# A change to a kernel

A Trainium2 kernel in raw Bass. Each change is traced through the code before it is run; then its result is given, and at the end why.

## The inputs

From the reference program:

~~~python
kernel_name = 'mk_prb_d2_jaxref_r8_5e99e5'
~~~

The reference program's inputs, by name, type and shape:

~~~text
L0_attn_x: float32 [8, 1024, 128]
L0_attn_g1: float32 [128]
L0_attn_b1: float32 [128]
L0_attn_Wqkv_a: float32 [128, 384]
L0_attn_bqkv_a: float32 [384]
L0_attn_Wp_a: float32 [128, 128]
L0_attn_bp_a: float32 [128]
L0_attn_Wqkv_s: float32 [128, 384]
L0_attn_bqkv_s: float32 [384]
L0_attn_Wo_s: float32 [128, 128]
L0_attn_bo_s: float32 [128]
L0_attn_Wo: float32 [128, 128]
L0_attn_bo: float32 [128]
L0_attn_gm: float32 [128]
L0_attn_bm: float32 [128]
L0_attn_W1: float32 [128, 512]
L0_attn_b1m: float32 [512]
L0_attn_W2: float32 [512, 128]
L0_attn_b2m: float32 [128]
L0_ffn_router_w: float32 [128, 8]
L0_ffn_router_b: float32 [8]
L0_ffn_w1: float32 [8, 128, 256]
L0_ffn_b1: float32 [8, 256]
L0_ffn_w2: float32 [8, 256, 128]
L0_ffn_b2: float32 [8, 128]
L1_attn_Wg_w: float32 [128, 128]
L1_attn_Wg_b: float32 [128]
L1_attn_Wr_w: float32 [128, 128]
L1_attn_Wr_b: float32 [128]
L1_attn_Wk_w: float32 [128, 128]
L1_attn_Wk_b: float32 [128]
L1_attn_Wv_w: float32 [128, 128]
L1_attn_Wv_b: float32 [128]
L1_attn_Wo_w: float32 [128, 128]
L1_attn_Wo_b: float32 [128]
L1_attn_mg: float32 [128]
L1_attn_mr: float32 [128]
L1_attn_mk: float32 [128]
L1_attn_mv: float32 [128]
L1_attn_w: float32 [16, 8]
L1_attn_u: float32 [16, 8]
L1_ffn_router_w: float32 [8, 128]
L1_ffn_w1: float32 [8, 128, 512]
L1_ffn_w2: float32 [8, 512, 128]
~~~

## The kernel

This version passes the check below. Parts that the changes do not touch are left out, as marked.

~~~python
from contextlib import ExitStack
import concourse.bass as bass
from concourse import mybir
ALU = mybir.AluOpType
ACT = mybir.ActivationFunctionType
F32 = mybir.dt.float32
BF16 = mybir.dt.bfloat16
U32 = mybir.dt.uint32
I32 = mybir.dt.int32
AX_X = mybir.AxisListType.X
P = 128
GT = 4
GC = GT * P
# ... lines 14 to 16 left out
ARENA = 18880
REG = 16384
def build(nc, I, out):
    B, L, D = I["L0_attn_x"].shape
    H = I["L1_attn_w"].shape[0]
    E = D // H
    TILES = B * L // P
    NG = TILES // GT
    EX = I["L0_ffn_w1"].shape[0]
    F0 = I["L0_ffn_w1"].shape[2]
    F1 = I["L1_ffn_w1"].shape[2]
    FM = I["L0_attn_W1"].shape[1]
    C0, C1, CM = F0 // P, F1 // P, FM // P
# ... lines 30 to 36 left out
    NT = 2 * TILES + EX
    XR = 8
    assert NT % XR == 0 and REG >= B * L + P * EX
    hT_d = nc.dram_tensor("hT_d", [NG, P, GC], F32, kind="Internal").ap()
    xs_d = [nc.dram_tensor(f"xs_d{i}", [EX * REG, D], F32, kind="Internal").ap() for i in range(2)]
# ... lines 42 to 44 left out
    with ExitStack() as ctx:
        def sb(name, shape, dt=F32):
            return ctx.enter_context(nc.sbuf_tensor(name, shape, dt))
        def sem(name):
            return ctx.enter_context(nc.semaphore(name))
        X = sb("X", [P, TILES, D])
# ... lines 51 to 54 left out
        cum = [sb(f"cum{i}", [P, (1 + i) * GT + 1, EX]) for i in range(2)]
        prod = sb("prod", [P, 2, 2 * GT, EX])
        dtmp = sb("dtmp", [P, 2, 2 * GT])
        ones = sb("ones", [P, P])
        ebase = sb("ebase", [P, EX])
# ... lines 60 to 84 left out
        fb1 = sb("fb1", [P, EX, C0])
# ... lines 86 to 97 left out
        big = [sb(f"big{i}", [P, H * GC // 2]) for i in range(4)]
# ... lines 99 to 118 left out
        arena = sb("arena", [P, ARENA])
        used = [0]
        def carve(*shape, dt=F32):
            n = 1
            for d in shape:
                n *= d
            w = n if dt == F32 else (n + 1) // 2
            a = arena[:, used[0]:used[0] + w]
            used[0] += w
            assert used[0] <= ARENA, used[0]
            if dt != F32:
                a = a.bitcast(dt)
            if len(shape) == 2:
                a = a.rearrange("p (a b) -> p a b", a=shape[0])
            if len(shape) == 3:
                a = a.rearrange("p (a b c) -> p a b c", a=shape[0], b=shape[1])
            return a
# ... lines 136 to 144 left out
        used[0] = 0
# ... lines 146 to 171 left out
        used[0] = 0
        xT = carve(L + 4)
        DF = carve(2, GC)
        MX = [big[2][:, i * 4 * GC:(i + 1) * 4 * GC].rearrange("p (c t) -> p c t", c=4) for i in range(2)]
        YN = [[big[3][:, (2 * i + q) * GC:(2 * i + q + 1) * GC].rearrange("p (j f) -> p j f", j=GT) for q in range(2)] for i in range(2)]
# ... lines 177 to 180 left out
        WK = carve(GC)
        RW = carve(GC)
        SQ = carve(GC)
# ... lines 184 to 210 stand in the diff
        assert used[0] <= ARENA, used
        ring = [ctx.enter_context(nc.psum_tensor(f"ring{i}", [P, 2, GC], F32)) for i in range(2)]
        psA = ctx.enter_context(nc.psum_tensor("psA", [P, GT, P], F32))
        psL = ctx.enter_context(nc.psum_tensor("psL", [P, GT, P], F32))
        psT = ctx.enter_context(nc.psum_tensor("psT", [P, GT, P], F32))
        psY = ctx.enter_context(nc.psum_tensor("psY", [P, GC], F32))
        SETUP = 5
        N_CONSTS = 43
        START = 64
        counters = []
        def counter(name):
            counters.append(sem(name))
            return counters[-1]
        class S:
            dturn = counter("dturn")
            dfree = counter("dfree")
            aturn = counter("aturn")
            afree = counter("afree")
# ... lines 229 to 234 left out
            hn = counter("hn")
# ... lines 236 to 266 left out
            ols = counter("ols")
# ... lines 268 to 301 left out
            facc = counter("facc")
            fact = counter("fact")
            fdown = counter("fdown")
            fup = counter("fup")
            rank = [counter("rank0"), counter("rank1")]
            dread = counter("dread")
            cum = [counter("cum0"), counter("cum1")]
            dest = [counter("dest0"), counter("dest1")]
# ... lines 310 to 315 stand in the diff
            tbl = counter("tbl")
            tab = counter("tab")
            ytab = counter("ytab")
            gath = [sem(f"gath{i}") for i in range(4)]
            comb = counter("comb")
            xs = [counter(f"xs{i}") for i in range(8)]
            ys = [counter("ys0"), counter("ys1")]
            xtp = counter("xtp")
            xt = counter("xt")
            wu = counter("wu")
            wd = counter("wd")
            mup = counter("mup")
            mact = counter("mact")
            mdn = counter("mdn")
            my = counter("my")
            hT_out = [counter("hT_out0"), counter("hT_out1")]
            sent = [counter("sent0"), counter("sent1")]
            fx = [counter("fx0"), counter("fx1")]
# ... lines 334 to 346 left out
            waits_alone = sem("waits_alone")
            ffnw = [sem("ffnw0"), sem("ffnw1")]
        def h_e(ap):
            return ap.rearrange("p (h e) -> p h e", e=E)
        N2 = NG // 2
# ... lines 352 to 358 left out
        def first(t):
# ... lines 360 to 372 left out
        dturn, aturn = {}, {}
        for g in PERIODS:
            for j in range(GT):
                for q in range(8):
# ... lines 377 to 383 left out
                    if 0 <= t - 1 < TILES and q in (4, 6):
                        dturn["lo"[q // 2 - 2], t - 1] = len(dturn)
                    if preps(g):
                        if at == (0, 7) or at == (1, 1):
                            aturn["p", n, j] = len(aturn)
                        if at >= (1, 3) and at <= (1, 6):
                            aturn["p", n, q - 1] = len(aturn)
                        if at == (1, 2) or at >= (1, 7) and at <= (2, 2):
                            dturn["p", n, 8 * j + q - 10] = len(dturn)
                        if at == (3, 0):
# ... lines 394 to 399 stand in the diff
        W1 = big[3][:, EX * DW:EX * DW + FM].rearrange("p (c f) -> p c f", c=CM)
# ... lines 401 to 430 stand in the diff
                    m = T.matmul(ring[i][:, c, :], W1[:, 2 * i + c, :], fx[par], start=True, stop=True)
                m.then_inc(S.fup, 1)
            def down(g, par):
                pe.wait_ge(S.fact, 4 * g + 4 + START)
                pe.wait_ge(S.facc, g - 1 + START)
                for j in range(GT):
                    for c in range(CM):
                        T.matmul(psO[par][:, j, :], HS[par][:, c, j * P:(j + 1) * P], W2[:, c, :], start=(c == 0), stop=False)
                    m = T.matmul(psO[par][:, j, :], ones_row[:, :], b2m_row[:, :], start=False, stop=True)
                m.then_inc(S.fdown, 1)
# ... lines 441 to 453 left out
        def mlp_act(act):
            V = nc.scalar
            with act.Fori(0, N2) as b:
                for par in range(2):
                    g = 2 * b + par
                    act.wait_ge(S.fdown, g - 1 + START)
                    for i in range(2):
                        act.wait_ge(S.fup, 2 * g + i + 1 + START)
                        for c in range(2):
                            V.activation(HS[par][:, 2 * i + c, :], ring[i][:, c, :], ACT.Gelu, bias=b1m[:, 2 * i + c:2 * i + c + 1])\
                                .then_inc(S.fact, 1)
# ... lines 465 to 476 stand in the diff
            base = (tiles + 1) * n + START
            c = cum[layer]
            if layer == 0 and n > 0:
                pool.wait_ge(S.dturn, dturn["r", n - 1] + 1 + START)
            if layer == 1:
                pool.wait_ge(S.rank[1], n + START)
            pool.sem_inc(S.waits_alone, 1)
            V.tensor_copy(c[:, 0, :], c[:, tiles, :]).then_inc(S.cum[layer], 1)
            pool.wait_ge(S.rt1 if layer else S.rt0, osum_at)
            pool.sem_inc(S.waits_alone, 1)
# ... lines 487 to 496 left out
        def destinations(dve, layer, n, o, read):
            V = nc.vector
            tiles = (1 + layer) * GT
            base = 4 * n + START
# ... lines 501 to 505 left out
        def destinations_end(dve, layer, n):
            V = nc.vector
            tiles = (1 + layer) * GT
            base = 4 * n + START
# ... lines 510 to 517 left out
        def scatter(pool, layer, n, slot, src):
# ... lines 519 to 521 left out
            for k in range(2):
                for j in range(tiles):
                    nc.gpsimd.indirect_dma_start(out=xs_d[layer][:, :],
                                                 out_offset=bass.IndirectOffsetOnAxis(ap=didx[layer][slot][:, k, j:j + 1], axis=0),
                                                 in_=src(j), in_offset=None).then_inc(S.scat[layer][slot], 16)
        def clear_ends(pool, layer):
            pool.wait_ge(S.zero, 2 * layer + 2 + START)
            pool.sem_inc(S.waits_alone, 1)
            for e in range(EX):
                nc.gpsimd.indirect_dma_start(out=xs_d[layer][:, :], out_offset=bass.IndirectOffsetOnAxis(ap=zidx[:, e:e + 1], axis=0),
                                             in_=prod[:, :, :, :].rearrange("p a b c -> p (a b c)"), in_offset=None).then_inc(S.zeros, 16)
        def totals(pe, layer, bank):
            T = nc.tensor
            n = (NG, B)[layer]
# ... lines 536 to 587 stand in the diff
                sp.wait_ge(S.scat[layer][q], 16 * TILES)
# ... lines 589 to 609 stand in the diff
        def moe_pool(pool, layer):
            V = nc.gpsimd
            first = NT * layer
# ... lines 613 to 630 stand in the diff
            early(0, 0, 0)
            early(1, 1, 0)
            middle(0, 0)
# ... lines 634 to 647 stand in the diff
            first = NT * layer
            chunks = CH[layer]
            def turn(i, s, k):
                pe.wait_ge(S.xs[s], 16 * (NT // XR * layer + k + 1) + START)
                pe.wait_ge(S.xt, first + i - 1 + START)
                T.transpose(ring[1][:, s % 2, 0:P], XB[:, s, :], ident[:, :]).then_inc(S.xtp, 1)
            def up(i, s):
                pe.wait_ge(S.xt, first + i + 1 + START)
# ... lines 656 to 689 stand in the diff
            def features(i, s, k):
                dve.wait_ge(S.xtp, first + i + 1 + START)
                dve.wait_ge(S.mup, first + i - 1 + START)
                V.tensor_copy(XTm[s % 2], ring[1][:, s % 2, 0:P]).then_inc(S.xt, 1)
            def result(i, s, k):
                dve.wait_ge(S.mdn, first + i + 1 + START)
# ... lines 696 to 702 stand in the diff
                pass
            moe_steps(dve, features, nothing, result)
# ... lines 705 to 716 stand in the diff
            for k in range(2):
                if k == 1:
                    dve.wait_ge(S.comb, 8 * (NG * layer + n) + 4 + START)
                for j in range(GT):
                    t = GT * n + j
                    V.scalar_tensor_tensor(out=X[:, t, :], in0=src[:, k, j, :], scalar=wk[layer][:, t, k:k + 1], in1=X[:, t, :],
                                           op0=ALU.mult, op1=ALU.add).then_inc(S.comb, 1)
        def tail_sp(sp):
            for n in range(NG):
                sp.wait_ge(S.comb, 8 * (NG + n + 1) + START)
                sp.sem_inc(S.waits_alone, 1)
                sp.dma_start(out_d[n], X[:, n * GT:(n + 1) * GT, :]).then_inc(S.out, 16)
            sp.wait_ge(S.out, 16 * NG)
        def tail_pool(pool):
# ... lines 731 to 743 stand in the diff
        def mixer_order(prologue, batch):
# ... lines 745 to 750 stand in the diff
                pool.wait_ge(S.lnc, 12 * n + 8 + START)
                pool.sem_inc(S.waits_alone, 1)
                V.tensor_scalar(rstd, mv[:, :, 1], EPS, 1.0, ALU.add, ALU.mult).then_inc(S.lnc_rstd, 1)
                pool.wait_ge(S.lnc_rstd, 2 * n + 1 + START)
                pool.sem_inc(S.waits_alone, 1)
                V.tensor_tensor(rstd, rstd, half[:, :], ALU.pow).then_inc(S.lnc_rstd, 1)
            def differences(b):
                pool.wait_ge(S.xT, 2 * b + 2 + START)
                pool.sem_inc(S.waits_alone, 1)
                pool.wait_ge(S.xT0, b + 1 + START)
                pool.sem_inc(S.waits_alone, 1)
                for q in range(2):
                    V.tensor_tensor(DF[:, q, :], xT[:, 1 + q * GC:1 + (q + 1) * GC], xT[:, q * GC:(q + 1) * GC], ALU.subtract)\
                        .then_inc(S.diff, 1)
            def gate(n, q):
                pool.wait_ge(S.cs, n + 1 + START)
                pool.sem_inc(S.waits_alone, 1)
                pool.wait_ge(S.rs, n + 2 - q + START)
                pool.sem_inc(S.waits_alone, 1)
# ... lines 770 to 802 stand in the diff
        def mixer_act(act):
            V = nc.scalar
            def features(n, q):
# ... lines 806 to 808 left out
                if q == 1:
                    act.wait_ge(S.xT, n + 1 + START)
                    V.activation(xT[:, 0:1], xT[:, L:L + 1], ACT.Copy).then_inc(S.xT0, 1)
# ... lines 812 to 844 left out
                V.activation(RS, RS, ACT.Exp, scale=-0.5).then_inc(S.rs, 2)
            mixer_order(prologue, batch)
# ... lines 847 to 853 stand in the diff
                    V.bn_stats(st6[:, j, :], X[:, bass.ds(n * GT + j, 1), :].rearrange("p a d -> p (a d)")).then_inc(S.lnc, 1)
                dve.wait_ge(S.lnc, 12 * n + 4 + START)
                dve.sem_inc(S.waits_alone, 1)
# ... lines 857 to 896 left out
            def add(n):
                dve.wait_ge(S.mo, n + 1 + START)
                xg = X[:, bass.ds(n * GT, GT), :]
# ... lines 900 to 906 left out
            def batch(b, follows, more):
# ... lines 908 to 928 left out
                destinations(dve, 1, b, psY[:, 160:160 + 2 * GT * EX], S.dread)
                dve.wait_ge(S.dread, b + 1 + START)
                destinations_end(dve, 1, b)
                centred(n + 1, 1)
# ... lines 933 to 939 stand in the diff
            T = nc.tensor
            def features(n, q):
# ... lines 942 to 984 left out
            def batch(b, follows, more):
# ... lines 986 to 998 left out
                rank_of(pe, 1, b, psY[:, 160:160 + 2 * GT * EX]).then_inc(S.rank[1], 1)
                centre(n + 1)
                if more:
                    router(n + 2, 0, b + 1)
# ... lines 1003 to 1048 stand in the diff
            pass
        def state_of(t):
            b, r = divmod(t, 2 * GT)
# ... lines 1052 to 1055 left out
        def _(sp):
            def load(dst, src, scattered=False):
                sp.dma_start(dst, src, allow_slow_non_contiguous=scattered).then_inc(S.loaded, 16)
                n_load[0] += 16
# ... lines 1060 to 1092 left out
            def stack(n, pair):
                s, par = n % 3, n % 2
# ... lines 1095 to 1103 left out
                row = 0
# ... lines 1105 to 1121 left out
            def hidden_store(n):
                sp.wait_ge(S.hT, n + 1 + START)
                sp.dma_start(hT_d[n], hT).then_inc(S.hT_out[n % 2], 16)
            def first_weights():
                sp.wait_ge(S.aturn, aturn["s", TILES - GT, 7] + 1 + START)
                sp.dma_start(w_up[0][:, :, 0:F0], I["L0_ffn_w1"].rearrange("e d f -> d e f")).then_inc(S.ffnw[0], 16)
                for c in range(C0):
# ... lines 1129 to 1136 stand in the diff
                    sp.dma_start(X[:, n * GT:(n + 1) * GT, :], xr_d[n]).then_inc(S.xload, 16)
            tokens(0)
            for g in PERIODS:
                if g > 0:
                    residual_load(g - 1)
                if g + 3 < NG:
# ... lines 1143 to 1148 stand in the diff
                    stack(g + 2, 0)
                if g == NG - 1:
                    residuals(0, NG - 2)
# ... lines 1152 to 1157 left out
            residuals(NG - 2, NG)
            sp_rest(sp)
        @block.gpsimd
        def _(pool):
            V = nc.gpsimd
            done = 0
# ... lines 1164 to 1211 left out
            def norm(n):
                base = 6 * n + START
# ... lines 1214 to 1284 left out
            def dispatch(n, i):
# ... lines 1286 to 1290 left out
                nc.gpsimd.indirect_dma_start(out=xs_d[0][:, :], out_offset=bass.IndirectOffsetOnAxis(ap=didx[0][n % 2][:, k, j:j + 1], axis=0),
                                             in_=XN[n % 4][:, j, :], in_offset=None).then_inc(S.scat[0][n % 2], 16)
            def select(t, q):
                w = PB[q % 4]
                pool.wait_ge(S.afree, aturn["s", t, q] + 1 + START)
                if first(t):
                    own = w.rearrange("p a b c -> p (a b c)")[:, 0:2 * P].rearrange("p (a c) -> p a c", a=2)
                else:
                    own = w[:, :, 1, :]
                    V.affine_select(out=w[:, :, 0, :], in_=w[:, :, 0, :], compare_op=ALU.is_gt, fill=0.0, base=0, pattern=[[0, 2], [-1, P]],
# ... lines 1301 to 1306 stand in the diff
                    t = GT * g + j
                    for q in range(8):
                        at = j, q
                        if attends(g) and q % 2 == 0 and q > 0:
# ... lines 1311 to 1316 stand in the diff
                            if at == (0, 3):
                                norm(n)
# ... lines 1319 to 1358 left out
        def _(act):
# ... lines 1360 to 1377 left out
            def bank(*key):
                act.wait_ge(S.aturn, aturn[key] + 1 + START)
                return ring[1][:, aturn[key] % 2, :]
# ... lines 1381 to 1489 left out
        def route_start(eng, steps, read, read_at, n, logits, layer):
            V = nc.vector
            tiles = (1 + layer) * GT
            base = (13 + 2 * tiles) * n + START
# ... lines 1494 to 1499 left out
        def route_sum(eng, steps, exps, n, layer):
            V = nc.vector
            tiles = (1 + layer) * GT
            base = (13 + 2 * tiles) * n + START
# ... lines 1504 to 1510 left out
        def route_top(eng, steps, n, layer):
            V = nc.vector
            tiles = (1 + layer) * GT
            base = (13 + 2 * tiles) * n + START
# ... lines 1515 to 1552 left out
        def _(dve):
# ... lines 1554 to 1580 left out
            def bank(*key):
                dve.wait_ge(S.dturn, dturn[key] + 1 + START)
                return ring[0][:, dturn[key] % 2, :]
# ... lines 1584 to 1684 left out
            for g in PERIODS:
                n = g + 2
                for j in range(GT):
                    t = GT * g + j
                    for q in range(8):
# ... lines 1690 to 1710 left out
                        if preps(g):
# ... lines 1712 to 1740 left out
                                route_weights(dve, S.rt0, n, 0)
                            if at == (3, 0):
# ... lines 1743 to 1748 stand in the diff
            T = nc.tensor
            pe.wait_ge(S.loaded, n_load[0])
            pe.wait_ge(S.consts, N_CONSTS)
            for i in range(8):
                m = T.transpose(ring[i // 4][:, 0, :].rearrange("p (a b) -> p a b", a=GT)[:, i % 4, :], wsq[:, i, :], ident[:, :])
            m.then_inc(S.wT, 1)
            T.transpose(psY[:, 0:EX], rw1r[:, :], ident[0:EX, 0:EX])
# ... lines 1756 to 1770 left out
            def dbank(*key):
                pe.wait_ge(S.dfree, dturn[key] - 1 + START)
                return ring[0][:, dturn[key] % 2, :]
# ... lines 1774 to 1931 left out
            for g in PERIODS:
                n = g + 2
                for j in range(GT):
                    t = GT * g + j
                    for q in range(8):
# ... lines 1937 to 1968 left out
                        if preps(g):
# ... lines 1970 to 1978 left out
                                token_major(n, 8 * j + q - 15)
                            if at == (3, 0):
# ... lines 1981 to 1986 stand in the diff
    import numpy as _np
    import concourse.bacc as _bacc
# ... lines 1989 to 1991 left out
    arrays, I = {}, {}
    for name in inputs:
        a = _np.ascontiguousarray(inputs[name])
        arrays[f"in_{name}_dram"] = a
        I[name] = nc.dram_tensor(f"in_{name}_dram", a.shape, _mybir.dt.from_np(a.dtype), kind="ExternalInput").ap()
# ... lines 1997 to 2001 left out
~~~

## The check

Each version is built for the chip and then run in the instruction-level simulator with its race detector on. The run must end, and the outputs must be finite and agree with the reference within bounds. A version can fail by a data race, a semaphore race, a deadlock, NaN or inf, wrong values, a read of memory that it has not written, or a refusal by the build. The simulator fills memory that was never written with NaN and refuses most reads of bytes that still belong to an earlier tile.

## Change 1, to the kernel above

~~~diff
--- before.py
+++ after.py
@@ -184,27 +184,29 @@
         CS = carve(2, GC)
         RS = carve(2, GC)
         OT = carve(2, GC)
-        GB = [carve(2, GT, P) for _ in range(2)]
+        GB = [half_[:, i * 2 * GC:(i + 1) * 2 * GC].rearrange("p (k j f) -> p k j f", k=2, j=GT)
+              for half_, i in ((big[2], 0), (big[2], 1), (big[2], 2), (big[2], 3), (big[3], 2), (big[3], 3))]
         GL = [big[3][:, i * 2 * GC:(i + 1) * 2 * GC].rearrange("p (k j f) -> p k j f", k=2, j=GT) for i in range(4)]
         XB = DF.rearrange("p q (a t) -> p (q a) t", t=P)
         XTm = [carve(P) for _ in range(2)]
         HM = [carve(GC) for _ in range(2)]
-        WBU = [carve(GC) for _ in range(2)]
-        WBD = [carve(GC) for _ in range(2)]
+        WBU = [carve(GC) for _ in range(4)]
+        WBD = [carve(GC) for _ in range(4)]
         YB = [carve(2, P) for _ in range(2)]
-        i128 = carve(NT)
-        eidf = carve(NT)
-        xoff = carve(NT)
-        ttmp = carve(NT)
-        tab = carve(2 * NT).bitcast(I32).rearrange("p (a n) -> p a n", a=2)
-        ti = carve(EX).bitcast(I32)
-        szf = carve(EX)
-        last = carve(1)
-        gap = carve(EX)
-        cend = carve(EX)
-        yacc = carve(2, TILES)
-        ytmp = carve(2, TILES)
-        ytab = [carve(2 * TILES).bitcast(U32).rearrange("p (k t) -> p k t", k=2) for _ in range(2)]
+        def tables_at(place):
+            used[0] = place
+            a = {k: carve(NT) for k in ("i128", "eidf", "xoff", "ttmp")}
+            a["tab"] = carve(2 * NT).bitcast(I32).rearrange("p (a n) -> p a n", a=2)
+            a["ti"] = carve(EX).bitcast(I32)
+            a.update({k: carve(EX) for k in ("szf", "gap", "cend")})
+            a["last"] = carve(1)
+            a.update({k: carve(2, TILES) for k in ("yacc", "ytmp")})
+            a["ytab"] = carve(2 * TILES).bitcast(U32).rearrange("p (k t) -> p k t", k=2)
+            return a
+        TB = [tables_at(place) for place in (L + 4 + 12 * GC, used[0])]
+        MERGED = 3 * NG // 4
+        used[0] = ARENA - 2 * (TILES - GT * MERGED)
+        LATE = carve(2 * (TILES - GT * MERGED)).bitcast(U32).rearrange("p (k t) -> p k t", k=2)
         used[0] = L + 4 + 2 * GC
         fx = [carve(GC) for _ in range(2)]
         HS = [carve(4, GC) for _ in range(2)]
@@ -310,6 +312,9 @@
             scat = [[sem("scat00"), sem("scat01")], [sem("scat10"), sem("scat11")]]
             scattered = counter("scattered")
             total = counter("total")
+            tsize = counter("tsize")
+            fbias = sem("fbias")
+            ffnm = sem("ffnm")
             tabi = counter("tabi")
             zero = counter("zero")
             zeros = sem("zeros")
@@ -394,6 +399,8 @@
                             dturn["r", n] = len(dturn)
                     if maxes(g) and at == (3, 5):
                         aturn["m", g + 1] = len(aturn)
+                    if g == NG - 1 and at == (2, 0):
+                        dturn["z", 0] = len(dturn)
         UW, DW = F0 + C0, F0 + D
         w_up = [big[2][:, 0:EX * UW].rearrange("p (e f) -> p e f", e=EX), big[0][:, :].rearrange("p (e f) -> p e f", e=EX)]
         w_dn = [big[3][:, 0:EX * DW].rearrange("p (e f) -> p e f", e=EX), big[1][:, :].rearrange("p (e f) -> p e f", e=EX)]
@@ -401,30 +408,31 @@
         W2 = big[3][:, EX * DW + FM:EX * DW + 2 * FM].rearrange("p (c d) -> p c d", c=CM)
         psO = [psA, psL]
         CH = [C0, C1]
-        def mlp_sp(sp):
+        def mlp_load(sp, g, par):
+            sp.wait_ge(S.fup, 2 * (g - 1) + START)
+            sp.sem_inc(S.waits_alone, 1)
+            sp.dma_start(fx[par], hT_d[g]).then_inc(S.fx[par], 16)
+        def mlp_first(sp):
             for q in range(2):
                 sp.wait_ge(S.hT_out[q], 16 * N2 + START)
                 sp.sem_inc(S.waits_alone, 1)
                 sp.wait_ge(S.scat[0][q], 16 * TILES)
                 sp.sem_inc(S.waits_alone, 1)
-            def load(g, par):
-                sp.wait_ge(S.fup, 2 * (g - 1) + START)
-                sp.sem_inc(S.waits_alone, 1)
-                sp.dma_start(fx[par], hT_d[g]).then_inc(S.fx[par], 16)
-            load(0, 0)
-            load(1, 1)
+            mlp_load(sp, 0, 0)
+            mlp_load(sp, 1, 1)
+        def mlp_sp(sp):
             sp.dma_start(w_up[1], I["L1_ffn_w1"].rearrange("e d f -> d e f")).then_inc(S.ffnw[1], 16)
             sp.dma_start(w_dn[1].rearrange("p e (c d) -> p e c d", c=C1), I["L1_ffn_w2"].rearrange("e (c f) d -> f e c d", c=C1))\
                 .then_inc(S.ffnw[1], 16)
             with sp.Fori(1, N2) as b:
-                load(2 * b, 0)
-                load(2 * b + 1, 1)
+                mlp_load(sp, 2 * b, 0)
+                mlp_load(sp, 2 * b + 1, 1)
         def mlp_pe(pe):
             T = nc.tensor
-            pe.wait_ge(S.dfree, len(dturn) + START)
-            pe.wait_ge(S.afree, len(aturn) + START)
-            pe.wait_ge(S.ols, TILES + START)
-            pe.wait_ge(S.ffnw[0], 96)
+            pe.wait_ge(S.mact, 2 * NT + START)
+            pe.wait_ge(S.xt, NT + START)
+            pe.wait_ge(S.my, NT + START)
+            pe.wait_ge(S.ffnm, 32)
             def up(g, par, i):
                 pe.wait_ge(S.fact, 2 * (2 * g + i - 1) + START)
                 for c in range(2):
@@ -465,12 +473,14 @@
         def mlp_dve(dve):
             V = nc.vector
             dve.wait_ge(S.xload, 16 * NG + START)
-            with dve.Fori(0, N2) as b:
-                for par in range(2):
-                    g = 2 * b + par
-                    dve.wait_ge(S.fdown, g + 1 + START)
-                    xg = X[:, bass.ds(g * GT, GT), :]
-                    V.tensor_tensor(xg, psO[par][:, :, :], xg, ALU.add).then_inc(S.facc, 1)
+            for g in range(NG):
+                dve.wait_ge(S.fdown, g + 1 + START)
+                xg = X[:, g * GT:(g + 1) * GT, :]
+                V.tensor_tensor(xg, psO[g % 2][:, :, :], xg, ALU.add).then_inc(S.facc, 1)
+                for n in range(MERGED * g // NG, MERGED * (g + 1) // NG):
+                    dve.wait_ge(S.facc, n + 1 + START)
+                    combine(dve, 0, n, gathered(n), n % 4, n // 4 + 1)
+            dve.wait_ge(S.facc, NG + START)
         def cumulate(pool, layer, n, osum_at):
             V = nc.gpsimd
             tiles = (1 + layer) * GT
@@ -536,52 +546,69 @@
             tiles = (1 + layer) * GT
             pe.wait_ge(S.cum[layer], (tiles + 1) * n + START)
             pe.wait_ge(S.dest[layer], 4 * n + START)
-            T.matmul(bank[:, 0:EX], ones[:, :], cum[layer][:, tiles, :], start=True, stop=True).then_inc(S.total, 1)
-        TBL = 45
-        def tables(dve, layer, bank):
+            return T.matmul(bank[:, 0:EX], ones[:, :], cum[layer][:, tiles, :], start=True, stop=True)
+        TBL = 44
+        def tables_start(dve, layer, bank, read):
             V = nc.vector
-            at = [START + layer * TBL]
-            def step(m, sem=None):
-                m.then_inc(S.tbl, 1)
-                at[0] += 1
-            def done():
-                dve.wait_ge(S.tbl, at[0])
-            dve.wait_ge(S.total, layer + 1 + START)
+            a, at = TB[layer], START + layer * TBL
             V.memset(prod[:, :, :, :], 0.0).then_inc(S.zero, 1)
             V.tensor_scalar(zidx[:, :], bank[:, 0:EX], pcol[:, 0:1], None, ALU.add).then_inc(S.zero, 1)
-            step(V.tensor_scalar(last, bank[:, EX - 1:EX], 1.0, None, ALU.add))
-            step(V.scalar_tensor_tensor(out=ti, in0=bank[:, 0:EX], scalar=float(P - 1), in1=ebase[:, :], op0=ALU.add, op1=ALU.subtract))
-            done()
-            step(V.tensor_scalar(ti, ti, 7, 7, ALU.logical_shift_right, ALU.logical_shift_left))
-            done()
-            step(V.tensor_copy(szf, ti))
-            done()
-            step(V.tensor_tensor_scan(cend, ones[:, 0:EX], szf, 0.0, ALU.mult, ALU.add))
-            step(V.tensor_scalar(gap, szf, -1.0, float(REG), ALU.mult, ALU.add))
-            step(V.memset(eidf, 0.0))
-            step(V.tensor_copy(xoff, i128))
-            done()
-            for e in range(EX - 1):
-                step(V.tensor_scalar(ttmp, i128, cend[:, e:e + 1], gap[:, e:e + 1], ALU.is_ge, ALU.mult))
-                step(V.scalar_tensor_tensor(out=eidf, in0=i128, scalar=cend[:, e:e + 1], in1=eidf, op0=ALU.is_ge, op1=ALU.add))
-                done()
-                step(V.tensor_tensor(xoff, xoff, ttmp, ALU.add))
-                done()
-            step(V.tensor_scalar(tab[:, 0, :], xoff, last, None, ALU.min))
-            V.tensor_copy(tab[:, 1, :], eidf).then_inc(S.tab, 1)
-            done()
-            step(V.tensor_copy(yacc, dt[layer][:, :, :]))
-            done()
-            for e in range(1, EX):
-                step(V.scalar_tensor_tensor(out=ytmp, in0=dt[layer][:, :, :], scalar=float(e * REG),
-                                            in1=gap[:, e - 1:e].unsqueeze(2).to_broadcast([P, 2, TILES]), op0=ALU.is_ge, op1=ALU.mult))
-                done()
-                step(V.tensor_tensor(yacc, yacc, ytmp, ALU.subtract))
-                done()
-            V.tensor_copy(ytab[layer][:, :, :], yacc).then_inc(S.ytab, 1)
-            assert at[0] == START + (layer + 1) * TBL, at
-        def moe_sp(sp, layer):
-            first = NT * layer
+            V.tensor_scalar(a["last"], bank[:, EX - 1:EX], 1.0, None, ALU.add).then_inc(S.tbl, 1)
+            V.scalar_tensor_tensor(out=a["ti"], in0=bank[:, 0:EX], scalar=float(P - 1), in1=ebase[:, :], op0=ALU.add, op1=ALU.subtract)\
+                .then_inc(read, 1)
+            V.tensor_copy(a["xoff"], a["i128"]).then_inc(S.tbl, 1)
+            V.memset(a["eidf"], 0.0).then_inc(S.tbl, 1)
+        def tables_sizes(dve, layer):
+            V = nc.vector
+            a, at = TB[layer], START + layer * TBL + 3
+            V.tensor_scalar(a["ti"], a["ti"], 7, 7, ALU.logical_shift_right, ALU.logical_shift_left).then_inc(S.tbl, 1)
+            dve.wait_ge(S.tbl, at + 1)
+            V.tensor_copy(a["szf"], a["ti"]).then_inc(S.tbl, 1)
+            dve.wait_ge(S.tbl, at + 2)
+            V.tensor_tensor_scan(a["cend"], ones[:, 0:EX], a["szf"], 0.0, ALU.mult, ALU.add).then_inc(S.tbl, 1)
+            V.tensor_scalar(a["gap"], a["szf"], -1.0, float(REG), ALU.mult, ALU.add).then_inc(S.tbl, 1)
+        def tables_expert(dve, layer, e):
+            V = nc.vector
+            a, at = TB[layer], START + layer * TBL + 7 + 3 * e
+            dve.wait_ge(S.tbl, at)
+            V.tensor_scalar(a["ttmp"], a["i128"], a["cend"][:, e:e + 1], a["gap"][:, e:e + 1], ALU.is_ge, ALU.mult).then_inc(S.tbl, 1)
+            V.scalar_tensor_tensor(out=a["eidf"], in0=a["i128"], scalar=a["cend"][:, e:e + 1], in1=a["eidf"], op0=ALU.is_ge, op1=ALU.add)\
+                .then_inc(S.tbl, 1)
+            dve.wait_ge(S.tbl, at + 1)
+            V.tensor_tensor(a["xoff"], a["xoff"], a["ttmp"], ALU.add).then_inc(S.tbl, 1)
+        def tables_end(dve, layer):
+            V = nc.vector
+            a, at = TB[layer], START + layer * TBL + 28
+            dve.wait_ge(S.tbl, at)
+            V.tensor_scalar(a["tab"][:, 0, :], a["xoff"], a["last"], None, ALU.min).then_inc(S.tbl, 1)
+            V.tensor_copy(a["tab"][:, 1, :], a["eidf"]).then_inc(S.tab, 1)
+            V.tensor_copy(a["yacc"], dt[layer][:, :, :]).then_inc(S.tbl, 1)
+        def tables_rows(dve, layer, e):
+            V = nc.vector
+            a, at = TB[layer], START + layer * TBL + 30 + 2 * (e - 1)
+            dve.wait_ge(S.tbl, at)
+            V.scalar_tensor_tensor(out=a["ytmp"], in0=dt[layer][:, :, :], scalar=float(e * REG),
+                                   in1=a["gap"][:, e - 1:e].unsqueeze(2).to_broadcast([P, 2, TILES]), op0=ALU.is_ge, op1=ALU.mult)\
+                .then_inc(S.tbl, 1)
+            dve.wait_ge(S.tbl, at + 1)
+            V.tensor_tensor(a["yacc"], a["yacc"], a["ytmp"], ALU.subtract).then_inc(S.tbl, 1)
+            if e == EX - 1:
+                dve.wait_ge(S.tbl, at + 2)
+                V.tensor_copy(a["ytab"], a["yacc"]).then_inc(S.ytab, 1)
+                if layer == 0:
+                    V.tensor_copy(LATE, a["yacc"][:, :, GT * MERGED:TILES]).then_inc(S.ytab, 1)
+        def row_numbers(pool, layer):
+            V = nc.gpsimd
+            a = TB[layer]
+            V.iota(a["ttmp"].bitcast(I32), pattern=[[P, NT]], base=0, channel_multiplier=0).then_inc(S.tabi, 1)
+            pool.wait_ge(S.tabi, 2 * layer + 1 + START)
+            V.tensor_copy(a["i128"], a["ttmp"].bitcast(I32)).then_inc(S.tabi, 1)
+        def moe_load(sp, layer, i, s):
+            sp.wait_ge(S.xtp, NT * layer + i - XR + 1 + START)
+            sp.sem_inc(S.waits_alone, 1)
+            row = sp.value_load(TB[layer]["tab"][0:1, 0, bass.ds(i, 1)], min_val=0, max_val=EX * REG - P)
+            sp.dma_start(XB[:, s, :], xs_d[layer][bass.ds(row, P), :]).then_inc(S.xs[s], 16)
+        def moe_first(sp, layer):
             sp.wait_ge(S.tab, layer + 1 + START)
             sp.sem_inc(S.waits_alone, 1)
             for q in range(2):
@@ -589,21 +616,18 @@
                 sp.sem_inc(S.waits_alone, 1)
             sp.wait_ge(S.zeros, 16 * EX * (layer + 1))
             sp.sem_inc(S.waits_alone, 1)
-            def load(i, s):
-                sp.wait_ge(S.xtp, first + i - XR + 1 + START)
-                sp.sem_inc(S.waits_alone, 1)
-                row = sp.value_load(tab[0:1, 0, bass.ds(i, 1)], min_val=0, max_val=EX * REG - P)
-                sp.dma_start(XB[:, s, :], xs_d[layer][bass.ds(row, P), :]).then_inc(S.xs[s], 16)
+            for s in range(XR):
+                moe_load(sp, layer, s, s)
+        def moe_sp(sp, layer):
+            first = NT * layer
             def store(i, s):
                 sp.wait_ge(S.my, first + i + 2 + START)
                 sp.sem_inc(S.waits_alone, 1)
                 sp.dma_start(ys_d[layer].rearrange("(t p) d -> p t d", p=P)[:, bass.ds(i, 2), :], YB[s]).then_inc(S.ys[s], 16)
-            for s in range(XR):
-                load(s, s)
             with sp.Fori(0, NT // XR - 1) as k:
                 for s in range(0, XR, 2):
-                    load(XR * k + XR + s, s)
-                    load(XR * k + XR + s + 1, s + 1)
+                    moe_load(sp, layer, XR * k + XR + s, s)
+                    moe_load(sp, layer, XR * k + XR + s + 1, s + 1)
                     store(XR * k + s, s // 2 % 2)
             for s in range(0, XR, 2):
                 store(NT - XR + s, s // 2 % 2)
@@ -613,18 +637,18 @@
             uw, dw = (UW, F1)[layer], (DW, F1)[layer]
             pool.wait_ge(S.tab, layer + 1 + START)
             pool.sem_inc(S.waits_alone, 1)
-            with pool.Fori(0, NT // 2) as k:
-                for s in range(2):
-                    i = 2 * k + s
-                    e = pool.value_load(tab[0:1, 1, bass.ds(i, 1)], min_val=0, max_val=EX - 1)
-                    pool.wait_ge(S.mup, first + i - 1 + START)
+            with pool.Fori(0, NT // 4) as k:
+                for s in range(4):
+                    i = 4 * k + s
+                    e = pool.value_load(TB[layer]["tab"][0:1, 1, bass.ds(i, 1)], min_val=0, max_val=EX - 1)
+                    pool.wait_ge(S.mup, first + i - 3 + START)
                     pool.sem_inc(S.waits_alone, 1)
-                    pool.wait_ge(S.mact, 2 * (first + i - 1) + START)
+                    pool.wait_ge(S.mact, 2 * (first + i - 3) + START)
                     pool.sem_inc(S.waits_alone, 1)
                     V.tensor_copy(WBU[s][:, 0:uw], w_up[layer][:, bass.ds(e, 1), :].rearrange("p a f -> p (a f)")).then_inc(S.wu, 1)
-                    pool.wait_ge(S.mdn, first + i - 1 + START)
+                    pool.wait_ge(S.mdn, first + i - 3 + START)
                     pool.sem_inc(S.waits_alone, 1)
-                    pool.wait_ge(S.my, first + i - 1 + START)
+                    pool.wait_ge(S.my, first + i - 3 + START)
                     pool.sem_inc(S.waits_alone, 1)
                     V.tensor_copy(WBD[s][:, 0:dw], w_dn[layer][:, bass.ds(e, 1), :].rearrange("p a f -> p (a f)")).then_inc(S.wd, 1)
         def moe_steps(eng, early, middle, late):
@@ -634,14 +658,14 @@
             with eng.Fori(0, NT // XR - 1) as k:
                 for s in range(XR):
                     early(XR * k + s + 2, (s + 2) % XR, k + (s + 2) // XR)
-                    middle(XR * k + s + 1, (s + 1) % 2)
+                    middle(XR * k + s + 1, (s + 1) % 4)
                     late(XR * k + s, s, k)
             k = NT // XR - 1
             for s in range(XR):
                 if s + 2 < XR:
                     early(XR * k + s + 2, s + 2, k)
                 if s + 1 < XR:
-                    middle(XR * k + s + 1, (s + 1) % 2)
+                    middle(XR * k + s + 1, (s + 1) % 4)
                 late(XR * k + s, s, k)
         def moe_pe(pe, layer):
             T = nc.tensor
@@ -656,34 +680,35 @@
                 pe.wait_ge(S.wu, first + i + 1 + START)
                 pe.wait_ge(S.mact, 2 * (first + i - 1) + START)
                 for c in range(chunks):
-                    m = T.matmul(ring[0][:, s, c * P:(c + 1) * P], WBU[s][:, c * P:(c + 1) * P], XTm[s], start=True, stop=True)
+                    m = T.matmul(ring[0][:, s % 2, c * P:(c + 1) * P], WBU[s][:, c * P:(c + 1) * P], XTm[s % 2], start=True, stop=True)
                 m.then_inc(S.mup, 1)
             def down(i, s, k):
                 pe.wait_ge(S.mact, 2 * (first + i + 1) + START)
                 pe.wait_ge(S.wd, first + i + 1 + START)
                 pe.wait_ge(S.my, first + i - 1 + START)
                 for c in range(chunks):
-                    m = T.matmul(psO[s % 2][:, 0, :], HM[s % 2][:, c * P:(c + 1) * P], WBD[s % 2][:, c * P:(c + 1) * P],
+                    m = T.matmul(psO[s % 2][:, 0, :], HM[s % 2][:, c * P:(c + 1) * P], WBD[s % 4][:, c * P:(c + 1) * P],
                                  start=(c == 0), stop=(c == chunks - 1))
                 m.then_inc(S.mdn, 1)
             if layer == 0:
-                pe.wait_ge(S.fact, 4 * NG + START)
-                pe.wait_ge(S.facc, NG + START)
+                pe.wait_ge(S.dfree, len(dturn) + START)
+                pe.wait_ge(S.afree, len(aturn) + START)
+                pe.wait_ge(S.ols, TILES + START)
             moe_steps(pe, turn, up, down)
         def moe_act(act, layer):
             V = nc.scalar
             first = NT * layer
-            with act.Fori(0, NT // 2) as k:
-                for s in range(2):
-                    i = 2 * k + s
+            with act.Fori(0, NT // 4) as k:
+                for s in range(4):
+                    i = 4 * k + s
                     act.wait_ge(S.mup, first + i + 1 + START)
                     act.wait_ge(S.mdn, first + i - 1 + START)
                     if layer == 0:
                         for c in range(C0):
-                            V.activation(HM[s][:, c * P:(c + 1) * P], ring[0][:, s, c * P:(c + 1) * P], ACT.Relu,
+                            V.activation(HM[s % 2][:, c * P:(c + 1) * P], ring[0][:, s % 2, c * P:(c + 1) * P], ACT.Relu,
                                          bias=WBU[s][:, F0 + c:F0 + c + 1]).then_inc(S.mact, 1)
                     else:
-                        V.activation(HM[s], ring[0][:, s, :], ACT.Gelu).then_inc(S.mact, 2)
+                        V.activation(HM[s % 2], ring[0][:, s % 2, :], ACT.Gelu).then_inc(S.mact, 2)
         def moe_dve(dve, layer):
             V = nc.vector
             first = NT * layer
@@ -696,7 +721,7 @@
                 dve.wait_ge(S.ys[s // 2 % 2], 16 * (NT // 4 * layer + 2 * k + s // 4) + START)
                 y = YB[s // 2 % 2][:, s % 2, :]
                 if layer == 0:
-                    V.tensor_tensor(y, psO[s % 2][:, 0, :], WBD[s % 2][:, F0:F0 + D], ALU.add).then_inc(S.my, 1)
+                    V.tensor_tensor(y, psO[s % 2][:, 0, :], WBD[s % 4][:, F0:F0 + D], ALU.add).then_inc(S.my, 1)
                 else:
                     V.tensor_copy(y, psO[s % 2][:, 0, :]).then_inc(S.my, 1)
             def nothing(i, s):
@@ -705,12 +730,16 @@
         def gather(pool, layer, n, dst, slot, released):
             pool.wait_ge(S.comb, released)
             pool.sem_inc(S.waits_alone, 1)
+            late = layer == 0 and n >= MERGED
+            rows, skip = (LATE, GT * MERGED) if late else (TB[layer]["ytab"], 0)
             for k in range(2):
                 for j in range(GT):
                     t = GT * n + j
                     nc.gpsimd.indirect_dma_start(out=dst[:, k, j, :], out_offset=None, in_=ys_d[layer][:, :],
-                                                 in_offset=bass.IndirectOffsetOnAxis(ap=ytab[layer][:, k, t:t + 1], axis=0))\
+                                                 in_offset=bass.IndirectOffsetOnAxis(ap=rows[:, k, t - skip:t - skip + 1], axis=0))\
                         .then_inc(S.gath[slot], 16)
+        def gathered(n):
+            return GB[n % 4] if n < MERGED else GB[4 + n % 2]
         def combine(dve, layer, n, src, slot, count):
             V = nc.vector
             dve.wait_ge(S.gath[slot], 128 * count)
@@ -731,13 +760,13 @@
             for q in range(2):
                 pool.wait_ge(S.ys[q], 16 * (NT // 2) + START)
                 pool.sem_inc(S.waits_alone, 1)
-            pool.wait_ge(S.ytab, 2 + START)
+            pool.wait_ge(S.ytab, 3 + START)
             pool.sem_inc(S.waits_alone, 1)
             for n in range(NG):
                 gather(pool, 1, n, GL[n % 4], n % 4, 8 * (NG + n - 3) + START)
         def tail_dve(dve):
             for n in range(NG):
-                combine(dve, 1, n, GL[n % 4], n % 4, (8 if n % 4 < 2 else 0) + n // 4 + 1)
+                combine(dve, 1, n, GL[n % 4], n % 4, NG // 4 + n // 4 + 1)
         psAf = psA[:, :, :].rearrange("p a b -> p (a b)")
         psLf = psL[:, :, :].rearrange("p a b -> p (a b)")
         psTf = psT[:, :, :].rearrange("p a b -> p (a b)")
@@ -745,6 +774,19 @@
             prologue()
             for b in range(B):
                 batch(b, b > 0, b < B - 1)
+        def fetch(pool, n):
+            if n >= MERGED:
+                pool.wait_ge(S.fdown, NG + START)
+                pool.sem_inc(S.waits_alone, 1)
+            gather(pool, 0, n, gathered(n), n % 4, 8 * (n - (1 if n >= MERGED else 3)) + START)
+        def gather_pool(pool):
+            for q in range(2):
+                pool.wait_ge(S.ys[q], 16 * (NT // 4) + START)
+                pool.sem_inc(S.waits_alone, 1)
+            pool.wait_ge(S.ytab, 2 + START)
+            pool.sem_inc(S.waits_alone, 1)
+            for n in range(MERGED):
+                fetch(pool, n)
         def mixer_pool(pool):
             V = nc.gpsimd
             def rstd_of(n):
@@ -770,33 +812,24 @@
                 pool.wait_ge(S.mo, n - 1 + START)
                 pool.sem_inc(S.waits_alone, 1)
                 V.tensor_tensor(OT[:, q, :], CS[:, q, :], RS[:, q, :], ALU.mult).then_inc(S.ot, 1)
-            def fetch(n):
-                gather(pool, 0, n, GB[n % 2], n % 2, 8 * (n - 1) + START)
             def prologue():
-                for q in range(2):
-                    pool.wait_ge(S.ys[q], 16 * (NT // 4) + START)
-                    pool.sem_inc(S.waits_alone, 1)
-                pool.wait_ge(S.ytab, 1 + START)
-                pool.sem_inc(S.waits_alone, 1)
-                for n in range(2):
-                    fetch(n)
                 for n in range(2):
                     rstd_of(n)
-                    fetch(n + 2)
                 differences(0)
+                row_numbers(pool, 1)
             def batch(b, follows, more):
                 n = 2 * b
                 if more:
                     rstd_of(n + 2)
-                    if n + 4 < NG:
-                        fetch(n + 4)
                 cumulate(pool, 1, b, 29 * b + 25 + START)
                 if more:
                     rstd_of(n + 3)
                     differences(b + 1)
                 gate(n, 0)
-                if n + 5 < NG:
-                    fetch(n + 5)
+                if b in (0, B - 3):
+                    late = MERGED + 2 * (b > 0)
+                    fetch(pool, late)
+                    fetch(pool, late + 1)
                 scatter(pool, 1, b, b % 2, lambda j: YN[b % 2][j // GT][:, j % GT, :])
                 gate(n + 1, 1)
             mixer_order(prologue, batch)
@@ -847,7 +880,8 @@
         def mixer_dve(dve):
             V = nc.vector
             def merge(n):
-                combine(dve, 0, n, GB[n % 2], n % 2, n // 2 + 1)
+                if n >= MERGED:
+                    combine(dve, 0, n, gathered(n), n % 4, n // 4 + 1)
             def norm_stats(n):
                 dve.wait_ge(S.comb, 8 * n + 8 + START)
                 for j in range(GT):
@@ -933,7 +967,16 @@
                 if more:
                     mix(n + 2, 0)
             mixer_order(prologue, batch)
-            tables(dve, 1, psY)
+            dve.wait_ge(S.total, 1 + START)
+            dve.wait_ge(S.tabi, 4 + START)
+            tables_start(dve, 1, psY, S.tsize)
+            dve.wait_ge(S.tsize, 1 + START)
+            tables_sizes(dve, 1)
+            for e in range(EX - 1):
+                tables_expert(dve, 1, e)
+            tables_end(dve, 1)
+            for e in range(1, EX):
+                tables_rows(dve, 1, e)
             add(2 * B - 2)
             add(2 * B - 1)
         def mixer_pe(pe):
@@ -1003,46 +1046,38 @@
                     router(n + 3, 1, b + 1)
                 variance(n + 1)
             mixer_order(prologue, batch)
-            totals(pe, 1, psY)
+            totals(pe, 1, psY).then_inc(S.total, 1)
             output(2 * B - 2, 0, False)
             output(2 * B - 1, 1, False)
         def sp_rest(sp):
+            mlp_first(sp)
+            moe_sp(sp, 0)
             mlp_sp(sp)
-            moe_sp(sp, 0)
+            moe_first(sp, 1)
             moe_sp(sp, 1)
             tail_sp(sp)
         def pool_rest(pool):
-            V = nc.gpsimd
-            pool.wait_ge(S.ffnw[0], 64)
-            V.tensor_copy(w_up[0][:, :, F0:F0 + C0], fb1[:, :, :]).then_inc(S.tabi, 1)
-            pool.wait_ge(S.hn, 4 * NG + START)
-            V.iota(ttmp.bitcast(I32), pattern=[[P, NT]], base=0, channel_multiplier=0).then_inc(S.tabi, 1)
-            pool.wait_ge(S.tabi, 2 + START)
-            V.tensor_copy(i128, ttmp.bitcast(I32)).then_inc(S.tabi, 1)
-            clear_ends(pool, 0)
             moe_pool(pool, 0)
+            gather_pool(pool)
             mixer_pool(pool)
             clear_ends(pool, 1)
             pool.wait_ge(S.ffnw[1], 32)
             moe_pool(pool, 1)
             tail_pool(pool)
         def act_rest(act):
+            moe_act(act, 0)
             mlp_act(act)
-            moe_act(act, 0)
             mixer_act(act)
             moe_act(act, 1)
         def dve_rest(dve):
-            dve.wait_ge(S.tabi, 3 + START)
-            tables(dve, 0, psY)
+            moe_dve(dve, 0)
             mlp_dve(dve)
-            moe_dve(dve, 0)
             mixer_dve(dve)
             moe_dve(dve, 1)
             tail_dve(dve)
         def pe_rest(pe):
-            totals(pe, 0, psY)
+            moe_pe(pe, 0)
             mlp_pe(pe)
-            moe_pe(pe, 0)
             mixer_pe(pe)
             moe_pe(pe, 1)
         def nothing(*group):
@@ -1129,8 +1164,8 @@
                     sp.dma_start(w_dn[0][:, :, c * D:(c + 1) * D], I["L0_ffn_w2"][:, c * P:(c + 1) * P, :].rearrange("e f d -> f e d"))\
                         .then_inc(S.ffnw[0], 16)
                 sp.dma_start(w_dn[0][:, :, F0:F0 + D], I["L0_ffn_b2"].partition_broadcast(P)).then_inc(S.ffnw[0], 16)
-                sp.dma_start(W1, I["L0_attn_W1"].rearrange("d (c f) -> d c f", c=CM)).then_inc(S.ffnw[0], 16)
-                sp.dma_start(W2, I["L0_attn_W2"].rearrange("(c f) d -> f c d", c=CM)).then_inc(S.ffnw[0], 16)
+                sp.dma_start(W1, I["L0_attn_W1"].rearrange("d (c f) -> d c f", c=CM)).then_inc(S.ffnm, 16)
+                sp.dma_start(W2, I["L0_attn_W2"].rearrange("(c f) d -> f c d", c=CM)).then_inc(S.ffnm, 16)
             def residuals(a, b):
                 sp.wait_ge(S.xres_out, 16 * b + START)
                 for n in range(a, b):
@@ -1143,6 +1178,8 @@
                     tokens(g + 3)
                 if g == NG - 1:
                     first_weights()
+                if g == NG:
+                    moe_first(sp, 0)
                 if g > 0:
                     residual_store(g - 1)
                 if preps(g):
@@ -1301,6 +1338,9 @@
                                     channel_multiplier=1).then_inc(S.selb, 1)
                 V.affine_select(out=own, in_=own, compare_op=ALU.is_ge, fill=0.0, base=0, pattern=[[0, 2], [1, P]],
                                 channel_multiplier=-1).then_inc(S.selp, 1)
+            def expert_biases():
+                pool.wait_ge(S.ffnw[0], 64)
+                V.tensor_copy(w_up[0][:, :, F0:F0 + C0], fb1[:, :, :]).then_inc(S.fbias, 1)
             for g in PERIODS:
                 n = g + 2
                 for j in range(GT):
@@ -1311,6 +1351,12 @@
                             select(t, q - 1)
                         if 0 <= t - 1 < TILES and q == 0:
                             select(t - 1, 7)
+                        if g == NG - 1 and at == (0, 1):
+                            row_numbers(pool, 0)
+                        if g == NG - 1 and at == (2, 5):
+                            clear_ends(pool, 0)
+                        if g == NG and at == (0, 1):
+                            expert_biases()
                         if 0 <= n - 1 < NG and j < 2 and q % 2 == 1:
                             dispatch(n - 1, 4 * j + q // 2)
                         if preps(g):
@@ -1743,6 +1789,18 @@
                                 dispatch(n)
                         if maxes(g) and at == (3, 3):
                             max_rows(g + 1)
+                        if g == NG - 1 and at == (2, 0):
+                            dve.wait_ge(S.tabi, 2 + START)
+                            tables_start(dve, 0, bank("z", 0), S.dfree)
+                        if g == NG - 1 and at == (2, 1):
+                            dve.wait_ge(S.dfree, dturn["z", 0] + 1 + START)
+                            tables_sizes(dve, 0)
+                        if g == NG - 1 and at >= (2, 1) and at <= (2, 7):
+                            tables_expert(dve, 0, q - 1)
+                        if g == NG - 1 and at == (3, 0):
+                            tables_end(dve, 0)
+                        if g == NG - 1 and at >= (3, 1):
+                            tables_rows(dve, 0, q)
             dve_rest(dve)
         @block.tensor
         def _(pe):
@@ -1981,6 +2039,8 @@
                                 ranks(n)
                         if maxes(g) and at == (3, 5):
                             minus_rows(g + 1)
+                        if g == NG - 1 and at == (2, 0):
+                            totals(pe, 0, dbank("z", 0)).then_inc(S.dturn, 1)
             pe_rest(pe)
 _OUTS = [((8, 1024, 128), 'float32')]
 def kernel(**inputs):
~~~

### Trace

1. Hunks in order.
 - Carving: GB leaves the arena for six 1024-float views, four in `big[2]` and two in `big[3]`. WBU and WBD get four slots each. The tables become TB[0] and TB[1], plus LATE at the arena end.
 - Semaphores: `tsize`, `fbias`, `ffnm` are new. `dturn["z", 0]` is new.
 - mlp: sp code is split, pe waits change, dve is unrolled and merges 12 groups.
 - Tables are split into steps, TBL 45 to 44; `row_numbers`, `moe_load`, `moe_first` are new.
 - moe pool/pe/act turn over four slots.
 - gather/combine: slot is n % 4; `ytab` wait is 3 in the tail.
 - Mixer: late fetches only at b = 0 and B-3; table steps are called at its end.
 - Rest functions: moe 0 now precedes the mlp. The fb1 copy, iota and `clear_ends(0)` move into the last periods.
 - W1 and W2 loads count on `ffnm`.

2. Numbers. D = 128, TILES = 64, NG = 16. Old TBL: 8 + 3(EX-1) + 2 + 2(EX-1) = 45 gives EX = 8, so NT = 136. `S.mact` takes C0 increments per tile in layer 0 and is waited at 2 per tile, so C0 = 2, F0 = 256, UW = 258, DW = 384. MERGED = 12.

3. Arena. GB gives back 2048 floats and WBU/WBD take 2048, so YB's end does not move: 12548 + u, where u is the size of the left-out lines 177 to 180. One table set is 4·136 + 272 + 8 + 24 + 1 + 3·128 = 1233. TB[0] lies at 7172..8405, right behind HS (2052 + 1024 + 4096 = 7172). It must miss XTm at 6660 + u, which holds when u is at least 1745. The old total 13909 + u allowed u up to 4971. The deciding lines are left out. The attention layout under TB[0], XB and LATE is left out too. No finding rests on them.

4. Table counts. tables_start gives `tbl` 3 and sizes brings it to 7. Expert e waits 7+3e: e=0 makes 8 and 9, waits 8, makes 10; e=3 waits 16; e=6 ends at 28. tables_end gives 29 and 30. Rows e=1 waits 30, and e=7 waits 42 and ends at 44. The constant is 44, so layer 1 starts right. The raw `ti` is ordered by `dfree` in layer 0 and by `tsize` in layer 1. At (2,1)..(2,7), `q - 1` is 0..6; at (3,1)..(3,7) q is 1..7. All are covered.

5. `tabi`: layer 0 makes 2 and dve waits 2; layer 1 waits 3 inside, makes 4, and dve waits 4. `ytab`: layer 0 makes 2 (TB and LATE), layer 1 makes 3. `total` now counts layer 1 only and is waited at 1.

6. Four weight slots. At i=4 pool waits `mup` 1, `mact` 2, `mdn` 1, `my` 1: tile 0 has left slot 0. At i=70 it waits for 67, so tile 66, also slot 2, is done. At i=135 it waits 132, covering tile 131 in slot 3. The pe's middle slot is (s+1)%4 and late reads s%4, and XR is a multiple of 4. NT//4 = 34 trips, exact.

7. PSUM. Does the mlp meet moe's banks? It waits `mact` 272 for ring[0], `xt` 136 for ring[1], and `my` 136 for psA and psL. moe 0 now carries the `dfree`, `afree` and `ols` waits, and `len(dturn)` includes "z". The banks are handed over.

8. Gathers. GB[0..3] fill `big[2]` over w_up[0]: gather_pool waits both `ys` at 16·34, after every weight copy was consumed. n=5 waits comb for merges 0..1, freeing slot 1. In mlp_dve, g=1 merges n=0, g=8 reaches n=5, and g=15 merges n=11; each waits `facc` n+1. Late n=12 waits `fdown` 16, so W1 and W2 are read out. n=14 waits 8·13, through merge 12, which held GB[4]; n=15 waits through merge 13, as the old fetch(15) did at b=5. The place of merge(14) in dve's batch is left out. Counts on `gath` are 4 per slot, and the tail starts at 5.

9. SP at g = NG: moe_first waits `tab`, `scat` at 16·64 and `zeros` at 128. All come from pool and dve work of period NG-1 or before, and the first eight loads need no `xtp`. No cycle shows.

10. What did the removed block of pool_rest order? Old code: fb1 copy with `tabi` 1, iota with `tabi` 2, then `pool.wait_ge(S.tabi, 2 + START)`. That wait proved the write of `w_up[0][:, :, F0:F0 + C0]` complete before moe_pool read it. Now the write is in expert_biases: `V.tensor_copy(w_up[0][:, :, F0:F0 + C0], fb1[:, :, :]).then_inc(S.fbias, 1)`, at g = NG, (0,1).

11. Who waits on `fbias`? The name is new, so left-out unchanged lines cannot hold it. In the diff it stands in its declaration and in this increment only. moe_pool is printed whole: it waits `S.tab`, then at i=0 `mup` and `mact` below START, then runs `V.tensor_copy(WBU[s][:, 0:uw], w_up[layer][:, bass.ds(e, 1), :]...)` with uw = 258. Columns 256 and 257 are what the fb1 copy just wrote.

12. Could another wait cover it? `S.tab` was raised by dve in period NG-1, before this copy. `mup` and `mact` at i=0..2 are satisfied from the start, and from i=3 they follow the moe pool reads themselves. No printed instruction of another engine takes anything from the copy. After (0,1) of g = NG no select remains, since t-1 < 64 holds only at j = 0, q = 0.

13. Does Pool program order close it? The Trainium skill's GPSIMD page says completion does not hold back the next Pool instruction; the stale read it measured is across cores. Here each core reads its own partitions, so silicon may well be right. The kernel, though, separates such Pool pairs everywhere: `lnc_rstd` between the two writes of rstd, and `tabi` between iota and its copy in row_numbers. That points to a detector that counts same-engine read-after-write as unordered without a semaphore. In the printed code this pair has none.

14. Weighing. Counts, slots, banks and gathers agree. The arena overlays rest on left-out lines and stay a smaller risk, which would also mostly show as races. The fb1 write followed by the pool read of w_up[0], with `fbias` raised and never awaited, occurs on every schedule once the first experts are fetched. The forecast is a data race reported at moe_pool's first WBU copies in layer 0.

Verdict before the run: it fails with a data race (chance of passing: 22 in 100).

### Result

The version passed the check. It also gave the right result on a Trainium2 chip.

## Why change 1 passed

A near version failed with a data race:

~~~text
RaceCondition: Single-core race (core 0)
WRITE(arena) without proper synchronization with prior op WRITE(arena) which is Activation instruction #1457, but this WRITE is only synchronized with Activation instructions through #1456.
Prior Instruction I-9805 : ACT Activation wait:S[ot]>=78 out=[dt.float32@arena_set+8708:[[18880, 128], [1, 512]]] in=[dt.float32@psL_set:[[512, 128], [1, 512]], dt.float32@eps_col_set:[[1, 128], [1, 1]], 1, 0] func=ActivationFunctionType.Ln  update:S[lnv]++1
Current Instruction I-16523 : DVE TensorCopy out=[dt.float32@arena_set+8677:[[18880, 128], [1, 136]]] in=[dt.float32@arena_set+8405:[[18880, 128], [1, 136]]]  update:S[tbl]++1
~~~

From that version to this one:

~~~diff
--- before.py
+++ after.py
@@ -204,5 +204,5 @@
             a["ytab"] = carve(2 * TILES).bitcast(U32).rearrange("p (k t) -> p k t", k=2)
             return a
-        TB = [tables_at(L + 4 + 12 * GC), tables_at(used[0])]
+        TB = [tables_at(place) for place in (L + 4 + 12 * GC, used[0])]
         MERGED = 3 * NG // 4
         used[0] = ARENA - 2 * (TILES - GT * MERGED)
~~~

The easiest place to break was where `TB[1]` lands. `tables_at` begins with `used[0] = place` and moves `used[0]`. The rule is Python's evaluation order, seen in the code. In `for place in (L + 4 + 12 * GC, used[0])` both places are read before either call, so `TB[1]` starts at the end of YB.

The near version evaluated `tables_at(used[0])` after the first call. That call ends at 7172 + 1233 = 8405, so `TB[1]` started there. The message agrees: its input at 8405 is `i128`, and its output at 8405 + 272 = 8677 is `xoff`, from `V.tensor_copy(a["xoff"], a["i128"])`. It covers 8677..8813. The Ln output covers 8708..9220, likely a row of RS, and its prior write was unordered with the copy.

If it is a row of RS, that address leaves two values for u: RS starts at 4612 + u, so u is 4096 if row 0 was written, or 3584 if row 1. YB ends at 12548 + u, so `TB[1]` takes 16644..17877 or 16132..17365, below LATE at 18848. `TB[0]`, ending at 8405, clears XTm at 6660 + u. The mixer does reuse the place of `TB[0]`, but its late groups read `LATE`.

The trace in hindsight. Steps 13 and 14 went wrong. Steps 10 and 11 are true: `S.fbias` is raised and never awaited in the printed code. Step 12 has one slip: the waits of moe_pool at i = 3 are also satisfied from the start, since they ask for `first + i - 3 + START`, which is START in layer 0; only from i = 4 do they follow earlier reads. Its conclusion that no other wait covers the copy holds for the printed code only. Step 13 took this for the whole kernel: in the left-out lines Pool runs `hidden_rstd(15)` at (2,1) of g = NG, after the copy at (0,1), and waits there on its own `lne_rstd` increment, which covers the copy. The GPSIMD page limits the hazard to partitions that a different core wrote, and each core takes its shares in turn. Both `V.tensor_copy(w_up[0][:, :, F0:F0 + C0], fb1[:, :, :])` and the WBU copy cover all 128 partitions from partition 0, so each core reads what it wrote itself. That was in the trace's own step. The simulator pass and the chip's right result agree with step 13's pair being covered by the `lne_rstd` wait.

Step 3 summed one table set and placed `TB[0]`, but never placed `TB[1]` or asked when `used[0]` is read inside `TB = [tables_at(place) for place in (L + 4 + 12 * GC, used[0])]`. Step 14's call that the overlays were the smaller risk was the wrong ranking. The counts in steps 4 to 7 hold. Step 8 has one slip: n = 5 is merged at g = 7, since 12·7 // 16 is 5 and 12·8 // 16 is 6, and g = 8 merges nothing. Its other counts hold.

To carry over. When a carving helper resets a shared offset, work out the moment each argument is read and write down every resulting address range. For a Pool write followed by a Pool read, look for a later Pool wait that covers the write before calling a missing semaphore a race.
